# A change to a kernel

A Trainium2 kernel in Tile. Each change is traced through the code before it is run; then its result is given, and at the end why.

## The inputs

From the reference program:

~~~python
kernel_name = 'mk_seq_postln_d2_jaxref_r4_d88a14'
~~~

The reference program's inputs, by name, type and shape:

~~~text
L0_attn_x: float32 [4, 2048, 256]
L0_attn_Wq: float32 [256, 256]
L0_attn_bq: float32 [256]
L0_attn_Wk: float32 [256, 256]
L0_attn_bk: float32 [256]
L0_attn_Wv: float32 [256, 256]
L0_attn_bv: float32 [256]
L0_attn_Wo: float32 [256, 256]
L0_attn_bo: float32 [256]
L0_attn_orf: float32 [64, 16]
L0_ffn_w_gate: float32 [704, 256]
L0_ffn_w_up: float32 [704, 256]
L0_ffn_w_down: float32 [256, 704]
L1_attn_wq: float32 [256, 256]
L1_attn_wk_a: float32 [64, 256]
L1_attn_wk_b: float32 [256, 64]
L1_attn_wv_a: float32 [64, 256]
L1_attn_wv_b: float32 [256, 64]
L1_attn_wo: float32 [256, 256]
L1_ffn_w_router: float32 [256, 8]
L1_ffn_wi: float32 [8, 256, 1024]
L1_ffn_wo: float32 [8, 1024, 256]
~~~

## The kernel

This version passes the check below. Parts that the changes do not touch are left out, as marked.

~~~python
import math
from contextlib import ExitStack
import numpy as np
import concourse.bass as bass
import concourse.tile as tile
from concourse import bass_utils, mybir
from concourse.bass import ds, ts
from concourse._compat import with_exitstack
F32 = mybir.dt.float32
F16 = mybir.dt.float16
BF16 = mybir.dt.bfloat16
I32 = mybir.dt.int32
U16 = mybir.dt.uint16
AF = mybir.ActivationFunctionType
ALU = mybir.AluOpType
AX = mybir.AxisListType
PSUM = bass.MemoryType.PSUM
DRAM = bass.MemoryType.DRAM
P = 128
NB = 4
S = 2048
D = 256
NH = 16
HD = 16
CH = 512
NC = NB * S // CH
CPB = S // CH
TT = CH // P
MF = 64
FI = 704
LAT = 64
KR = 49
SW = 64.0
SF = 256.0
SH = 64.0
EPS_PHI = 1e-6
LN_EPS = 1e-5
NE = 8
CAP = 160
HC = 80
NFF = 1024
class K:
    pass
def run_all(gen):
    for _ in gen:
        pass
def split_psum(k, ps, hi, lo, scale):
    nc = k.nc
    nc.scalar.activation(hi, ps, AF.Copy, scale=scale)
    nc.vector.scalar_tensor_tensor(lo, ps, scale, hi, ALU.mult, ALU.subtract)
def split_sbuf(k, src, hi, lo):
    nc = k.nc
    nc.vector.tensor_copy(hi, src)
    nc.vector.tensor_tensor(lo, src, hi, ALU.subtract)
def layernorm(k, s, x, n, np_=P):
    nc = k.nc
    st = k.small.tile([P, 4, 6], F32, name="ln_st")
    mv = k.small.tile([P, 4, 2], F32, name="ln_mv")
    ve = k.small.tile([P, 4], F32, name="ln_ve")
    y = k.small.tile([P, 4], F32, name="ln_y")
    a = k.small.tile([P, 4], F32, name="ln_a")
# ... lines 62 to 74 left out
def fp4(k, x, n, hi, lo, scale, clamp, hi2=None):
# ... lines 76 to 78 left out
    am = k.small.tile([P, 96], F32, name="q_am")
    rs = k.small.tile([P, 96], F32, name="q_rs")
    sc = k.small.tile([P, 96], F32, name="q_sc")
    t1 = k.small.tile([P, 96], F32, name="q_t1")
    shl = k.small.tile([P, 2, 96], F16, name="q_shl")
    sh = k.small.tile([P, 96], F32, name="q_sh")
    am, rs, sc, t1, sh = (v[:, :nb] for v in (am, rs, sc, t1, sh))
    nc.vector.tensor_reduce(am, x3, AX.X, ALU.max, apply_absolute_value=True)
    nc.vector.tensor_scalar(sc, am, 1.0 / 6.0, clamp, ALU.mult, ALU.max)
    nc.vector.tensor_scalar(t1, sc, 1.0 + 2.0**-22, None, ALU.mult)
    nc.vector.reciprocal(rs, t1)
    xn = k.w4.tile([P, n], F32, name="q_xn", tag="w4")
    xn3 = xn[:].rearrange("p (b e) -> p b e", e=16)
    nc.vector.tensor_tensor(xn3, x3, rs.unsqueeze(2).to_broadcast([P, nb, 16]), ALU.mult)
    nc.vector.tensor_scalar(sc, sc, scale, None, ALU.mult)
    nc.vector.tensor_scalar(t1, sc, float(2**15 + 1), None, ALU.mult)
    nc.vector.tensor_tensor(sh, t1, sc, ALU.subtract)
# ... lines 96 to 98 left out
    m16 = k.w2.tile([P, n], BF16, name="q_m", tag="w2")
# ... lines 100 to 102 left out
    )
    nc.vector.tensor_scalar(m16[:], m16[:], 1.5, float(2**22), ALU.max, ALU.mult)
    nc.vector.tensor_tensor(xn[:], xn[:], m16[:], ALU.add)
    q = k.w2.tile([P, n], F16, name="q_q", tag="w2")
    nc.vector.tensor_tensor(q[:], xn[:], m16[:], ALU.subtract)
    q3 = q[:].rearrange("p (b e) -> p b e", e=16)
    nc.vector.tensor_tensor(hi, q3, shl[:, 0, :nb].unsqueeze(2).to_broadcast([P, nb, 16]), ALU.mult)
    if hi2 is not None:
        nc.vector.tensor_tensor(hi2, q3, shl[:, 0, :nb].unsqueeze(2).to_broadcast([P, nb, 16]), ALU.mult)
    nc.vector.tensor_tensor(lo, q3, shl[:, 1, :nb].unsqueeze(2).to_broadcast([P, nb, 16]), ALU.mult)
def weight_T(k, w, o, i, dst, rot=False):
    nc = k.nc
    ot = (o + P - 1) // P
    op = min(o, P)
    ip = min(i, P)
    nat = k.w2.tile([P, ot, i], F32, name="w_nat", tag="w2")
    nc.sync.dma_start(nat[:op], w.rearrange("(t p) i -> p t i", p=op))
    for kt in range((i + P - 1) // P):
        ps = k.bgps.tile([P, 512], F32, name="w_ps", tag="bg")
        for t in range(ot):
            if rot:
                nc.tensor.matmul(ps[:ip, :o], nat[:op, t, kt * P : kt * P + ip], k.rot[:, t, :], start=t == 0, stop=t == ot - 1)
            else:
                nc.tensor.transpose(ps[:ip, t * P : t * P + op], nat[:op, t, kt * P : kt * P + ip], k.ident[:op, :op])
        split_psum(k, ps[:ip, :o], dst(kt, 0), dst(kt, 1), SW)
def setup_consts(k):
    nc, cp = k.nc, k.cp
    k.ident = cp.tile([P, P], F32, name="ident")
    nc.sync.dma_start(k.ident[:], k.c_f32[:, 0:P])
    k.nb = cp.tile([P, 32], F32, name="nb")
    nc.sync.dma_start(k.nb[:], k.c_f32[:, P : P + 32])
    k.zero16 = cp.tile([P, 260], F16, name="zero16")
    nc.gpsimd.memset(k.zero16[:], 0.0)
    k.ident_col = cp.tile([P, 1], F32, name="ones_col")
    nc.gpsimd.memset(k.ident_col[:], 1.0)
    k.mhalf = cp.tile([P, 4], F32, name="mhalf")
    nc.gpsimd.memset(k.mhalf[:], -0.5)
    k.b64 = cp.tile([P, 2, 2], F32, name="b64")
    k.b1 = cp.tile([P, 2, 2], F32, name="b1")
# ... lines 142 to 144 left out
    k.bv_bc = cp.tile([P, D], F32, name="bv_bc")
    nc.sync.dma_start(k.bv_bc[:], k.bv.unsqueeze(0).to_broadcast([P, D]))
def setup_l0(k):
    nc, cp = k.nc, k.cp
    k.wT = {}
    for n, w in (("k", k.Wk), ("v", k.Wv), ("q", k.Wq)):
        t = cp.tile([P, 2, 2, D], F16, name="wT_" + n)
# ... lines 152 to 154 left out
    on = k.w2.tile([P, HD], F32, name="orf_nat", tag="w2")
    nc.sync.dma_start(on[:MF], k.orf)
    ps = k.bgps.tile([P, 512], F32, name="orf_ps", tag="bg")
    nc.tensor.transpose(ps[:HD, :MF], on[:MF, :], k.ident[:MF, :MF])
    ohl = k.small.tile([P, 2, MF], F16, name="orf_hl", bufs=1)
    split_psum(k, ps[:HD, :MF], ohl[:HD, 0, :], ohl[:HD, 1, :], 2.0)
    k.phiW = cp.tile([P, P], F16, name="phiW")
    nc.vector.memset(k.phiW[:], 0.0)
    for seg in range(3):
        for ab in range(2):
            nc.sync.dma_start(
                k.phiW[seg * 32 + ab * 16 : seg * 32 + ab * 16 + 16, ab * MF : ab * MF + MF],
                ohl[:HD, 1 if seg == 2 else 0, :],
            )
    nc.sync.dma_start(k.phiW[96:100, :], k.c_phin)
    yield
def setup_l0b(k):
    nc, cp = k.nc, k.cp
    t = cp.tile([P, 2, 2, D], F16, name="wT_o")
# ... lines 174 to 176 left out
    bo = k.small.tile([1, D], F32, name="bo_f", bufs=1)
    bhl = k.small.tile([1, 2, D], F16, name="bo_hl", bufs=1)
# ... lines 179 to 181 left out
    k.bo2 = cp.tile([2, D], F16, name="bo2")
    for hl in range(2):
        nc.sync.dma_start(k.bo2[hl : hl + 1, :], bhl[:, hl, :])
    k.one2 = cp.tile([2, P], F16, name="one2")
    nc.vector.memset(k.one2[:], 1.0)
    yield
def setup_ffn(k):
    nc, cp = k.nc, k.cp
    k.wgu = cp.tile([P, 4, 2 * FI], F16, name="wgu")
    for r0 in range(0, 11, 4):
        r1 = min(r0 + 4, 11)
        nat = k.w4.tile([P, 4, D], F32, name="wg_nat", tag="w4")
        for r in range(r0, r1):
# ... lines 195 to 197 left out
            elif lo >= FI:
                nc.sync.dma_start(nat[:, r - r0, :], k.w_up[lo - FI : hi - FI, :])
            else:
                nc.sync.dma_start(nat[: FI - lo, r - r0, :], k.w_gate[lo:FI, :])
                nc.sync.dma_start(nat[FI - lo :, r - r0, :], k.w_up[: hi - FI, :])
        n = r1 - r0
        hq = k.w4.tile([P, 4, 2, D], F16, name="wg_hq", tag="w4")
# ... lines 205 to 209 left out
    k.wdA = cp.tile([P, 11, D], F16, name="wdA")
    k.wdB = cp.tile([P, 6, D], F16, name="wdB")
    for r in range(2):
        nat = k.w4.tile([P, FI], F32, name="wd_nat", tag="w4")
        nc.sync.dma_start(nat[:], k.w_down[r * P : (r + 1) * P, :])
        hh = k.w4.tile([P, 2 * FI], F16, name="wd_hh", tag="w4")
        ll = k.w2.tile([P, 768], F16, name="wd_ll", tag="w2")
# ... lines 217 to 222 left out
def setup_l1(k):
    nc, cp = k.nc, k.cp
    k.rot = k.w2.tile([P, 2, D], F32, name="rot", tag="w2")
    nc.sync.dma_start(k.rot[:], k.c_rot.rearrange("(t p) o -> p t o", p=P))
    t = cp.tile([P, 2, 2, D], F16, name="wT_q1")
    weight_T(k, k.wq1, D, D, lambda kt, hl: t[:, kt, hl, :], rot=True)
    k.wT["q1"] = t
    lt = cp.tile([P, 2, 2, P], F16, name="wT_lat")
    k.wT["lat"] = lt
    wb = cp.tile([P, 2, D], F16, name="wT_b")
# ... lines 233 to 237 left out
    vb = k.w2.tile([P, 2, D], F16, name="vb_tmp", tag="w2")
# ... lines 239 to 241 left out
    to = cp.tile([P, 2, 2, D], F16, name="wT_o1")
    weight_T(k, k.wo1, D, D, lambda kt, hl: to[:, kt, hl, :])
    k.wT["o1"] = to
    wr = k.small.tile([P, 2, NE], F32, name="wr_nat", bufs=1)
    nc.sync.dma_start(wr[:], k.w_router.rearrange("(t p) e -> p t e", p=P))
    k.wr = cp.tile([P, 2, 2, NE], F16, name="wr")
# ... lines 248 to 250 left out
    k.mask = cp.tile([P, 2, NH], F32, name="mask")
    nc.sync.dma_start(k.mask[:], k.c_f32[:, P + 32 : P + 64].rearrange("p (t h) -> p t h", t=2))
    m16 = k.w4.tile([NH, S], F16, name="m16", tag="w4")
# ... lines 254 to 257 left out
def load_split_T(k, c):
    nc = k.nc
    xt = k.w4.tile([P, TT, D], F32, name="x_t", tag="w4")
    nc.sync.dma_start(xt[:], k.x[c * CH : (c + 1) * CH, :].rearrange("(t p) f -> p t f", p=P))
    return split_T(k, xt)
def split_T(k, xt, pool=None):
    nc = k.nc
    tag = "p4" if pool else "w4"
    pool = pool or k.w4
    xs = pool.tile([P, TT, 2, D], F16, name="x_s", tag=tag)
    nc.vector.tensor_copy(xs[:, :, 0, :], xt[:])
    nc.vector.tensor_tensor(xs[:, :, 1, :], xt[:], xs[:, :, 0, :], ALU.subtract)
    xT = pool.tile([P, 4, CH], F16, name="x_T", tag=tag)
    for t in range(TT):
        nc.sync.dma_start(xT[:, :, t * P : (t + 1) * P], xs[:, t].rearrange("p s d -> p (s d)"), transpose=True)
    return xT
PAIRS = ((0, 0), (0, 1), (1, 0))
def proj_T(k, ps, w, m, xT):
    nc = k.nc
    n = 0
    for kt in range(2):
        for wl, xl in ((0, 0), (0, 1), (1, 0)):
            nc.tensor.matmul(ps, w[:, kt, wl, m * P : (m + 1) * P], xT[:, xl * 2 + kt, :], start=n == 0, stop=n == 5)
            n += 1
def proj_tok(k, ps, w, xT, t, extra=False):
    nc = k.nc
    n = 0
    for kt in range(2):
        for xl, wl in ((0, 0), (0, 1), (1, 0)):
            nc.tensor.matmul(ps, xT[:, xl * 2 + kt, t * P : (t + 1) * P], w[:, kt, wl, :], start=n == 0, stop=n == 5 and not extra)
            n += 1
def p1_chunk(k, c):
# ... lines 290 to 297 left out
    for n, side in enumerate(("k", "q")):
        for m in range(2):
            ps = k.bgps.tile([P, 512], F32, name="p_ps", tag="bg")
            proj_T(k, ps[:], k.wT[side], m, xT)
            hl = k.w2.tile([P, 2, CH], F16, name="p_hl", tag="w2")
            bi = 0 if side == "q" else 1
            sq = k.w2.tile([P, CH], F32, name="p_sq", tag="w2")
            nc.scalar.activation(sq[:], ps[:], AF.Square, bias=k.b1[:, bi, m : m + 1], scale=1.0 / SW)
            nc.scalar.activation(hl[:, 0, :], ps[:], AF.Identity, bias=k.b64[:, bi, m : m + 1])
            nc.vector.scalar_tensor_tensor(hl[:, 1, :], ps[:], k.b64[:, bi, m : m + 1], hl[:, 0, :], ALU.add, ALU.subtract)
# ... lines 308 to 312 left out
    nps = k.bgps.tile([P, 512], F32, name="n_ps", tag="bg")
    for m in range(4):
        nc.tensor.matmul(nps[m * 32 : m * 32 + 32, :], k.nb[:], sqs[m][:], start=True, stop=True)
    nhl = k.w2.tile([P, 2, CH], F16, name="n_hl", tag="w2")
    split_psum(k, nps[:], nhl[:, 0, :], nhl[:, 1, :], 1.0)
    for m in range(4):
        dst = k.d_phi["k" if m < 2 else "q"][c]
        for s in range(2):
            nc.sync.dma_start(dst[4 * (m % 2) : 4 * (m % 2) + 4, 96 + 2 * s : 98 + 2 * s, :], nhl[m * 32 : m * 32 + 8, s, :])
    yield
    for t in range(TT):
        ps = k.bgps.tile([P, 512], F32, name="v_ps", tag="bg")
        proj_tok(k, ps[:, :D], k.wT["v"], xT, t)
        nc.vector.scalar_tensor_tensor(
            v0[:, t, :, 0:HD], ps[:, :D].rearrange("p (h d) -> p h d", d=HD), 1.0 / SW,
            k.bv_bc[:].rearrange("p (h d) -> p h d", d=HD), ALU.mult, ALU.add,
        )
    yield
    if first:
        nc.tensor.matmul(k.kvps[:, : 4 * 65], k.zero16[:, 0:P], k.zero16[:, 0 : 4 * 65], start=True, stop=False, skip_group_check=True)
    ks = k.w8.tile([100, 8, CH], F16, name="k_s", tag="w8")
    nc.sync.dma_start(ks[:], k.d_phi["k"][c].rearrange("j r t -> r j t"))
    yield
    for t in range(TT):
        pk = k.phk[t % 2]
        for g in range(2):
            ps = k.bgps.tile([P, 512], F32, name="pk_ps", tag="bg")
            for j in range(4):
                nc.tensor.matmul(ps[:, j * P : (j + 1) * P], ks[:, 4 * g + j, t * P : (t + 1) * P], k.phiW[:100, :], start=True, stop=True)
            nc.scalar.activation(
                pk[:, 8 * g : 8 * g + 8, 0:MF], ps[:].rearrange("p (h m) -> p h m", m=MF), AF.Exp, scale=1.0 / 256.0
            )
        for h in range(NH):
            nc.tensor.matmul(
                k.kvps[(h % 4) * 32 : (h % 4) * 32 + 17, (h // 4) * 65 : (h // 4) * 65 + 65], v0[:, t, h, :], pk[:, h, :],
# ... lines 348 to 350 left out
def p1_end(k, b):
    nc = k.nc
    kv = k.w2.tile([P, 4, 65], F32, name="kv_s", tag="w2")
    nc.vector.tensor_copy(kv[:], k.kvps[:, : 4 * 65].rearrange("p (g m) -> p g m", m=65))
    e = k.small.tile([P, 4], F32, name="kv_e")
    nc.vector.tensor_scalar(e[:], kv[:, :, MF], EPS_PHI, None, ALU.mult)
    kt = k.w2.tile([P, 4, MF], F32, name="kv_t", tag="w2")
    nc.vector.tensor_tensor(kt[:], kv[:, :, 0:MF], e[:].unsqueeze(2).to_broadcast([P, 4, MF]), ALU.add)
    c1 = k.small.tile([P, 4], F32, name="kv_c")
# ... lines 360 to 364 left out
    for m in range(2):
        nc.sync.dma_start(cc[:, 0, m : m + 1], dv[8 * m : 8 * m + 8, 0:HD])
        nc.sync.dma_start(cc[:, 1, m : m + 1], dv[8 * m : 8 * m + 8, HD : HD + 1].to_broadcast([8, 16]))
    yield
    ps = k.bgps.tile([P, 512], F32, name="kvT_ps", tag="bg")
# ... lines 370 to 373 left out
    for o in range(2):
        src = ps[o * 64 : o * 64 + 64, :].rearrange("p (j a r) -> p j a r", a=2, r=32)[:, :, o, :]
        dst = kvb[o * 64 : o * 64 + 64].rearrange("p j (x a r) -> p j x a r", x=2, a=2)[:, :, :, o, :]
        nc.vector.tensor_copy(dst[:, :, 0, :], src[:, :, 0:HD])
        nc.vector.tensor_copy(dst[:, :, 1, :], src[:, :, HD : HD + 1].to_broadcast([64, 8, 16]))
    yield
def p2_chunk(k, c):
    nc = k.nc
    b = c // CPB
    qs = k.w8.tile([100, 8, CH], F16, name="q_s", tag="w8")
    nc.sync.dma_start(qs[:], k.d_phi["q"][c].rearrange("j r t -> r j t"))
    xt = k.w4.tile([P, TT, D], F32, name="x_t2", tag="w4")
# ... lines 386 to 388 left out
    dd = k.d_den[c]
    nums = []
    for m in range(2):
        ph = []
        for j in range(4):
            ps = k.bgps.tile([P, 512], F32, name="pq_ps", tag="bg")
            nc.tensor.matmul(ps[:], k.phiW[:100, :], qs[:, 4 * m + j, :], start=True, stop=True)
            e = k.w2.tile([P, CH], F32, name="phq", tag="w2")
            nc.scalar.activation(e[:], ps[:], AF.Exp, scale=1.0 / 256.0)
            ph.append(e)
        yield
        out = []
        for x in range(2):
            ps = k.bgps.tile([P, 512], F32, name="nd_ps", tag="bg")
            for j in range(4):
                nc.tensor.matmul(ps[j * 32 : j * 32 + 32, :], kvb[:, 4 * m + j, x * 32 : x * 32 + 32], ph[j][:], start=True, stop=True)
            o = k.w2.tile([P, CH], F32, name="nd", tag="w2")
            nc.scalar.activation(o[:], ps[:], AF.Identity, bias=cc[:, x, m : m + 1])
            out.append(o)
        nc.sync.dma_start(dd[8 * m : 8 * m + 8, :], out[1][0:P:16, :])
        nums.append(out[0])
        yield
    oT = k.w4.tile([P, 2, 2, CH], F16, name="o_T", tag="w4")
    normalise(k, dd, k.d_rden[c], nums, oT)
    yield
    s = k.w4.tile([P, TT, D], F32, name="s1", tag="w4")
    for t in range(TT):
        ps = k.bgps.tile([P, 512], F32, name="wo_ps", tag="bg")
        proj_tok(k, ps[:, :D], k.wT["o"], oT[:].rearrange("p s m t -> p (s m) t"), t, extra=True)
        nc.tensor.matmul(ps[:, :D], k.one2[:], k.bo2[:], start=False, stop=True)
        nc.vector.scalar_tensor_tensor(s[:, t, :], ps[:, :D], 1.0 / SW, xt[:, t, :], ALU.mult, ALU.add)
    yield
    x1 = k.w4.tile([P, TT, D], F32, name="x1", tag="w4")
    layernorm(k, s, x1, TT)
    yield
    xq = k.w4.tile([P, TT, 2, D], F16, name="xq", tag="w4")
    v = xq[:].rearrange("p t s (b e) -> p t s b e", e=16)
    xqT = k.w4.tile([P, 4, CH], F16, name="xqT", tag="w4")
# ... lines 427 to 430 left out
    s2 = k.w4.tile([P, TT, D], F32, name="s2", tag="w4")
    HF = FI // 2
    for t in range(TT):
        hn = k.w4.tile([P, FI], F32, name="h_n", tag="w4")
        for h in range(2):
            pss = []
            for u in range(2):
                ps = k.bgps.tile([P, 512], F32, name="gu_ps", tag="bg")
# ... lines 439 to 447 left out
            th = k.w2.tile([P, HF], F32, name="th", tag="w2")
            nc.scalar.activation(th[:], pss[0][:, :HF], AF.Tanh, scale=0.5 / SF)
            nc.vector.scalar_tensor_tensor(th[:], th[:], 1.0, pss[0][:, :HF], ALU.add, ALU.mult)
            nc.vector.scalar_tensor_tensor(hn[:, h * HF : (h + 1) * HF], pss[1][:, :HF], SH / (2 * SF * SF), th[:], ALU.mult, ALU.mult)
        yield
        hq = k.w4.tile([P, 2 * FI], F16, name="hq", tag="w4")
        v = hq[:].rearrange("p (s b e) -> p s b e", s=2, e=16)
        fp4(k, hn[:], FI, v[:, 0], v[:, 1], 1.0, 1e-12 * SH)
        hqT = k.w4.tile([P, 11, P], F16, name="hqT", tag="w4")
        nc.sync.dma_start(hqT[:], hq[:], transpose=True)
        yield
        ps = k.bgps.tile([P, 512], F32, name="dn_ps", tag="bg")
        for n in range(11):
            nc.tensor.matmul(ps[:, :D], hqT[:, n, :], k.wdA[:, n, :], start=n == 0, stop=False)
        for n in range(6):
            kk = P if n < 5 else 64
            nc.tensor.matmul(ps[:, :D], hqT[:kk, n, :], k.wdB[:kk, n, :], start=False, stop=n == 5)
        nc.vector.scalar_tensor_tensor(s2[:, t, :], ps[:, :D], 1.0 / (SH * SF), x1[:, t, :], ALU.mult, ALU.add)
        yield
    x2 = k.w4.tile([P, TT, D], F32, name="x2", tag="w4")
# ... lines 468 to 472 left out
    aq = k.w2.tile([P, 2, CH], F16, name="aq", tag="w2")
    for m in range(2):
        ps = k.bgps.tile([P, 512], F32, name="q1_ps", tag="bg")
        proj_T(k, ps[:], k.wT["q1"], m, x2T)
        hl = k.w2.tile([P, 2, CH], F16, name="q1_hl", tag="w2")
# ... lines 478 to 480 left out
        for seg, s in ((0, 0), (1, 1), (2, 0)):
            nc.sync.dma_start(dst[8 * m : 8 * m + 8, seg * 16 : seg * 16 + 16, :], hl[:, s, :])
        yield
    nc.sync.dma_start(k.d_aq[c], aq[:])
    ps = k.bgps.tile([P, 512], F32, name="lat_ps", tag="bg")
    proj_T(k, ps[:], k.wT["lat"], 0, x2T)
    lat = k.w2.tile([P, 2, CH], F16, name="lat", tag="w2")
    split_psum(k, ps[:], lat[:, 0, :], lat[:, 1, :], 16.0 / SW)
    yield
    wb = k.wT["b"]
    for m in range(2):
        ps = k.bgps.tile([P, 512], F32, name="k1_ps", tag="bg")
        for n, (wl, xl) in enumerate(PAIRS):
            nc.tensor.matmul(ps[:], wb[:LAT, wl, m * P : (m + 1) * P], lat[:LAT, xl, :], start=n == 0, stop=n == 2)
        hl = k.w2.tile([P, 2, CH], F16, name="k1_hl", tag="w2")
        split_psum(k, ps[:], hl[:, 0, :], hl[:, 1, :], 1.0 / SW)
        dst = k.d_k1[b].rearrange("j a r t -> (j a) r t")
        for seg, s in ((0, 0), (1, 0), (2, 1)):
            nc.sync.dma_start(dst[8 * m : 8 * m + 8, seg * 16 : seg * 16 + 16, tok], hl[:, s, :])
        nc.vector.tensor_reduce(k.kmx[b % 2][:, m, c % CPB : c % CPB + 1], hl[:, 0, :], AX.X, ALU.max, apply_absolute_value=True)
        yield
    v1 = k.v0s[0]
    for t in range(TT):
        ps = k.bgps.tile([P, 512], F32, name="v1_ps", tag="bg")
        for n, (xl, wl) in enumerate(PAIRS):
            nc.tensor.matmul(ps[:, :D], lat[LAT:, xl, t * P : (t + 1) * P], wb[LAT:, wl, :], start=n == 0, stop=n == 2)
        nc.vector.tensor_scalar(
            v1[:, t, :, 0:HD], ps[:, :D].rearrange("p (h d) -> p h d", d=HD), 1.0 / (16.0 * SW), None, ALU.mult
        )
    nc.sync.dma_start(k.d_v1[b][tok, :].rearrange("(t p) f -> p t f", p=P), v1[:].rearrange("p t h d -> p t (h d)"))
    yield
def normalise(k, den, rden, nums, oT, pool=None):
    nc = k.nc
    dc = k.small.tile([P, 64], F32, name="den_c")
    nc.sync.dma_start(dc[:], den.rearrange("h (s t) -> h s t", t=64))
    rc = k.small.tile([P, 64], F32, name="den_r")
    nc.vector.reciprocal(rc[:], dc[:])
    nc.sync.dma_start(rden.rearrange("h (s t) -> (h s) t", t=64), rc[:])
    for m in range(2):
        rb = (pool or k.w2).tile([P, CH], F32, name="den_b", tag="p2" if pool else "w2")
        nc.sync.dma_start(rb[:], rden[8 * m : 8 * m + 8, :].unsqueeze(1).to_broadcast([8, 16, CH]))
        nc.vector.tensor_tensor(rb[:], rb[:], nums[m][:], ALU.mult)
        split_sbuf(k, rb[:], oT[:, 0, m, :], oT[:, 1, m, :])
    return dc
def p2_end(k, b):
    nc = k.nc
    km = k.small.tile([P, 2], F32, name="km")
    nc.vector.tensor_reduce(km[:], k.kmx[b % 2][:], AX.X, ALU.max)
    kb = k.small.tile([P, 2, NH], F16, name="kmb")
    nc.vector.tensor_tensor(kb[:], k.mask[:], km[:].unsqueeze(2).to_broadcast([P, 2, NH]), ALU.mult)
    for c in range(CPB):
        aq = k.w2.tile([P, 2, CH], F16, name="aq_r", tag="w2")
        nc.sync.dma_start(aq[:], k.d_aq[b * CPB + c])
        ps = k.bgps.tile([P, 512], F32, name="m_ps", tag="bg")
        for m in range(2):
            nc.tensor.matmul(ps[:NH, :], kb[:, m, :], aq[:, m, :], start=m == 0, stop=m == 1)
        mr = k.small.tile([NH, CH], F16, name="m_row", bufs=2)
        nc.scalar.activation(mr[:], ps[:NH, :], AF.Copy, scale=1.0 / 16.0)
        nc.sync.dma_start(k.d_q1[b * CPB + c].rearrange("j a r t -> (j a) r t")[:, KR - 1, :], mr[:])
        yield
def attention(k, b, advance):
    nc = k.nc
    pend = []
    def av(job):
        kb, hg, vt, pts = job
        for h in range(4):
            nc.tensor.matmul(
                k.ops[h * 32 : h * 32 + 17, :], vt[:, kb, h, :], pts[h // 2][:, (h % 2) * 512 : (h % 2) * 512 + 512],
                start=kb == 0, stop=kb == 15,
            )
    kvts = {}
    def load_kv(hg):
        kt = k.kst.tile([P, 2, S], F16, name="k_st")
        for a in range(2):
            nc.sync.dma_start(kt[a * 64 : a * 64 + KR, :, :], k.d_k1[b][2 * hg : 2 * hg + 2, a].rearrange("j r t -> r j t"))
        vt = k.vst.tile([P, 16, 4, 17], F32, name="v_st")
        nc.sync.dma_start(
            vt[:].rearrange("p t h d -> p t (h d)"), k.d_v1[b][:, hg * 68 : (hg + 1) * 68].rearrange("(t p) d -> p t d", p=P)
        )
        return kt, vt
    qts = {}
    def load_q(qc):
        qt = k.qst.tile([P, 8, CH], F16, name="q_st")
        for a in range(2):
            nc.sync.dma_start(qt[a * 64 : a * 64 + KR, :, :], k.d_q1[b * CPB + qc][:, a].rearrange("j r t -> r j t"))
        qts[qc] = qt
    load_q(0)
    kv = load_kv(0)
    for qc in range(CPB):
        c = b * CPB + qc
        if qc + 1 < CPB:
            load_q(qc + 1)
        qt = qts.pop(qc)
        for hg in range(4):
            kt, vt = kv
            if qc + 1 < CPB or hg < 3:
                kv = load_kv((hg + 1) % 4)
            for kb in range(16):
                pts = []
                for hp in range(2):
                    st = k.stps.tile([P, 1024], F32, name="st")
                    for a in range(2):
                        nc.tensor.matmul(
                            st[:, a * 512 : (a + 1) * 512], kt[a * 64 : a * 64 + KR, hp, kb * P : (kb + 1) * P],
                            qt[a * 64 : a * 64 + KR, 2 * hg + hp, :], start=True, stop=True,
                        )
                    p = k.pt.tile([P, 1024], F32, name="p_t")
                    nc.scalar.activation(p[:], st[:], AF.Exp, scale=0.25 / 256.0)
                    pts.append(p)
                if pend:
                    av(pend.pop())
                    if kb == 0:
                        evac(k, *done)
                pend.append((kb, hg, vt, pts))
                done = (c, hg)
                advance()
    av(pend.pop())
    evac(k, *done)
def evac(k, c, hg):
    nc = k.nc
    o = k.osb.tile([P, CH], F32, name="o_sb")
    nc.vector.tensor_copy(o[:], k.ops[:])
    nc.sync.dma_start(k.d_o1[c][4 * hg : 4 * hg + 4].rearrange("h r t -> (h r) t"), o[:])
    if hg == 3:
        k.bg.append(post_chunk(k, c, True))
def post_chunk(k, c, normal):
    nc = k.nc
    oT = k.p4.tile([P, 2, 2, CH], F16, name="o1_T", tag="p4")
    nums = []
    for m in range(2):
        o = k.p2.tile([P, CH], F32, name="o1_n", tag="p2")
        nc.sync.dma_start(o[:], k.d_o1[c][8 * m : 8 * m + 8, 0:HD, :])
        nums.append(o)
    yield
    dc = normalise(k, k.d_o1[c][:, HD, :], k.d_rden[c], nums, oT, k.p2)
    if normal:
        g = k.small.tile([P, 2, 64], F32, name="ok")
        nc.vector.tensor_scalar(g[:, 0], dc[:], 2.0**-80, None, ALU.is_ge)
        nc.vector.tensor_scalar(g[:, 1], dc[:], 2.0**100, None, ALU.is_le)
        nc.vector.tensor_reduce(k.okc[:, c : c + 1], g[:].rearrange("p a b -> p (a b)"), AX.X, ALU.min)
    yield
    x2 = k.p4.tile([P, TT, D], F32, name="x2_r", tag="p4")
    nc.sync.dma_start(x2[:], k.d_x2[c].rearrange("(t p) f -> p t f", p=P))
    s = k.p4.tile([P, TT, D], F32, name="s3", tag="p4")
    for t in range(TT):
        ps = k.bgps.tile([P, 512], F32, name="wo1_ps", tag="bg")
        proj_tok(k, ps[:, :D], k.wT["o1"], oT[:].rearrange("p s m t -> p (s m) t"), t)
        nc.vector.scalar_tensor_tensor(s[:, t, :], ps[:, :D], 1.0 / SW, x2[:, t, :], ALU.mult, ALU.add)
    yield
    x3 = k.p4.tile([P, TT, D], F32, name="x3", tag="p4")
    layernorm(k, s, x3, TT)
    nc.sync.dma_start(k.d_x3[c * CH : (c + 1) * CH, :].rearrange("(t p) f -> p t f", p=P), x3[:])
    yield
    x4 = k.p4.tile([P, TT, D], F32, name="x4", tag="p4")
    layernorm(k, x3, x4, TT)
    nc.sync.dma_start(k.out[c * CH : (c + 1) * CH, :].rearrange("(t p) f -> p t f", p=P), x4[:])
    x3T = split_T(k, x3, k.p4)
    yield
    ps = k.bgps.tile([P, 512], F32, name="rt_ps", tag="bg")
    for t in range(TT):
        proj_tok(k, ps[:, t * NE : (t + 1) * NE], k.wr, x3T, t)
    nc.vector.tensor_scalar(k.lg[:, c * TT : (c + 1) * TT, :], ps[:, : TT * NE].rearrange("p (t e) -> p t e", e=NE), 1.0 / SW, None, ALU.mult)
    yield
def moe_route(k, g):
    nc, mp = k.nc, k.mp
    G = 32
    lg = k.lg[:, g * G : (g + 1) * G, :]
    mx = mp.tile([P, G], F32, name="r_mx")
    nc.vector.tensor_reduce(mx[:], lg, AX.X, ALU.max)
    pr = mp.tile([P, G, NE], F32, name="r_pr")
    bc8 = lambda v: v.unsqueeze(2).to_broadcast([P, G, NE])
    nc.vector.tensor_tensor(pr[:], lg, bc8(mx[:]), ALU.subtract)
    nc.scalar.activation(pr[:], pr[:], AF.Exp)
    nc.vector.tensor_reduce(mx[:], pr[:], AX.X, ALU.add)
    nc.vector.reciprocal(mx[:], mx[:])
    nc.vector.tensor_tensor(pr[:], pr[:], bc8(mx[:]), ALU.mult)
    iota8 = k.c_iota[:, 0:NE].unsqueeze(1).to_broadcast([P, G, NE])
    gate = mp.tile([P, 2, G], F32, name="r_gate")
    idx = mp.tile([P, 2, G], F32, name="r_idx")
    oh = mp.tile([P, 2, G, NE], F16, name="r_oh")
    eq = mp.tile([P, G, NE], F32, name="r_eq")
    for kk in range(2):
        nc.vector.tensor_reduce(gate[:, kk], pr[:], AX.X, ALU.max)
        nc.vector.tensor_tensor(eq[:], pr[:], bc8(gate[:, kk]), ALU.is_equal)
        nc.vector.scalar_tensor_tensor(eq[:], eq[:], -8.0, iota8, ALU.mult, ALU.add)
        nc.vector.tensor_reduce(idx[:, kk], eq[:], AX.X, ALU.min)
        nc.vector.tensor_scalar(idx[:, kk], idx[:, kk], 8.0, None, ALU.add)
        nc.vector.tensor_tensor(oh[:, kk], iota8, bc8(idx[:, kk]), ALU.is_equal)
        if kk == 0:
            nc.vector.scalar_tensor_tensor(pr[:], oh[:, kk], -2.0, pr[:], ALU.mult, ALU.add)
    KT = 2 * G
    psA = k.mps.tile([P, 512], F32, name="r_psA", tag="mps")
    psB = k.mps.tile([P, 512], F32, name="r_psB", tag="mps")
# ... lines 674 to 676 left out
    tot = mp.tile([P, KT, NE], F32, name="r_tot")
    cur = mp.tile([P, KT, NE], F32, name="r_cur", bufs=2)
# ... lines 679 to 681 left out
    while sh < KT:
        nxt = mp.tile([P, KT, NE], F32, name="r_cur", bufs=2)
# ... lines 684 to 690 left out
    pos = mp.tile([P, KT], F32, name="r_pos")
# ... lines 692 to 694 left out
    half = mp.tile([P, KT], F32, name="r_half")
    nval = mp.tile([P, KT], F32, name="r_nval")
    eh = mp.tile([P, KT], F32, name="r_eh")
    slot = mp.tile([P, 2, G], F32, name="r_slot")
# ... lines 699 to 710 left out
    A = mp.tile([P, KT, HC], F32, name="r_A")
# ... lines 712 to 714 left out
    o16 = mp.tile([P, KT, 16], F32, name="r_o16")
    bc16 = lambda v, n: v.unsqueeze(2).to_broadcast([P, n, 16])
    nc.vector.tensor_tensor(o16[:], k.c_iota[:, 0:16].unsqueeze(1).to_broadcast([P, KT, 16]), bc16(eh[:], KT), ALU.is_equal)
    B = mp.tile([P, KT, 3, 16], F32, name="r_B")
# ... lines 719 to 722 left out
    ps = k.mps.tile([P, 512], F32, name="r_ps", tag="mps")
    for i in range(KT):
        nc.tensor.matmul(ps[:HC, :48], A[:, i, :], B[:, i].rearrange("p v h -> p (v h)"), start=i == 0, stop=i == KT - 1)
    st = k.mk.tile([HC, 3, 16], F32, name=f"slots{g}")
    nc.vector.tensor_copy(st[:], ps[:HC, :48].rearrange("p (v h) -> p v h", h=16))
    f = mp.tile([HC, 2, 16], F32, name="r_f")
    ii = k.mk.tile([HC, 3, 16], I32, name=f"idx{g}")
    off = float(g * 2 * S)
    nc.vector.tensor_scalar(f[:, 0], st[:, 0], -1.0, 0.0, ALU.add, ALU.max)
    nc.vector.tensor_scalar(ii[:, 0], f[:, 0], off, None, ALU.add)
    nc.vector.tensor_scalar(f[:, 1], st[:, 0], 0.0, 1.0e6, ALU.is_equal, ALU.mult)
# ... lines 734 to 737 left out
def moe(k):
    with ExitStack() as es:
        k.mk = es.enter_context(k.tc.tile_pool(name="mk", bufs=1))
        k.mps = es.enter_context(k.tc.tile_pool(name="mps", bufs=6, space=PSUM))
        moe_body(k, es)
def moe_body(k, es):
    nc = k.nc
    zr = k.mk.tile([1, D], F32, name="zero_row")
    nc.vector.memset(zr[:], 0.0)
    nc.sync.dma_start(k.d_y[2 * NE * CAP : 2 * NE * CAP + 1, :], zr[:])
    with k.tc.tile_pool(name="mp", bufs=1) as k.mp:
        sts = [moe_route(k, g) for g in range(2)]
    k.mw = es.enter_context(k.tc.tile_pool(name="mw", bufs=1))
    k.mt = es.enter_context(k.tc.tile_pool(name="mt", bufs=2))
    xg = [k.mk.tile([HC, 16, D], F32, name=f"x_slots{g}") for g in range(2)]
    yg = [k.mk.tile([HC, 16, D], F32, name=f"y_slots{g}") for g in range(2)]
# ... lines 754 to 762 left out
    for e in range(NE):
        wif = k.mw.tile([P, 2, NFF], F32, name="wi_f")
        nc.sync.dma_start(wif[:], k.wi[e].rearrange("(t p) f -> p t f", p=P))
        wof = k.mw.tile([P, 8, D], F32, name="wo_f")
        nc.sync.dma_start(wof[:], k.wo[e].rearrange("(t p) f -> p t f", p=P))
        wih = k.mw.tile([P, 2, 2, NFF], F16, name="wi_h")
        woh = k.mw.tile([P, 2, 8, D], F16, name="wo_h")
        for w, h in ((wif, wih), (wof, woh)):
            wf = w[:].rearrange("p a b -> p (a b)")
            h0, h1 = (h[:, s].rearrange("p a b -> p (a b)") for s in range(2))
            nc.scalar.activation(h0, wf, AF.Copy, scale=SF)
            nc.vector.scalar_tensor_tensor(h1, wf, SF, h0, ALU.mult, ALU.subtract)
        xT = k.mt.tile([P, 4, 2 * CAP], F16, name="xe_T")
        for g in range(2):
            xs = k.mt.tile([HC, 2, 2, D], F16, name="xe_s")
# ... lines 778 to 781 left out
        hT = k.mt.tile([P, 2, 8, 2 * CAP], F16, name="h_T", bufs=1)
        for m in range(8):
            ps = k.mps.tile([P, 512], F32, name="h_ps", tag="mps")
# ... lines 785 to 789 left out
            nc.scalar.activation(hT[:, 0, m, :], ps[:, : 2 * CAP], AF.Relu)
            nc.vector.scalar_tensor_tensor(hT[:, 1, m, :], ps[:, : 2 * CAP], 0.0, hT[:, 0, m, :], ALU.max, ALU.subtract)
        yT = k.mt.tile([P, 2, 2 * CAP], F32, name="y_T")
        for m in range(2):
            ps = k.mps.tile([P, 512], F32, name="y_ps", tag="mps")
            n = 0
            for kt in range(8):
                for wl, xl in PAIRS:
                    nc.tensor.matmul(ps[:, : 2 * CAP], woh[:, wl, kt, m * P : (m + 1) * P], hT[:, xl, kt, :], start=n == 0, stop=n == 23)
                    n += 1
            nc.scalar.activation(yT[:, m, :], ps[:, : 2 * CAP], AF.Copy, scale=1.0 / (SF * SF))
        for g in range(2):
            for hf in range(2):
                ps = k.mps.tile([P, 512], F32, name="yt_ps", tag="mps")
# ... lines 804 to 810 left out
    for g in range(2):
        for i0 in range(0, 16, 4):
            yo = k.mt.tile([HC, 4, D], F32, name="y_o")
            xo = k.mt.tile([HC, 4, D], F32, name="x_o")
# ... lines 815 to 828 left out
def natural_T(k, w, o, i, dst, rot=None):
    nc = k.nc
    ot, op, ip = (o + P - 1) // P, min(o, P), min(i, P)
    nat = k.fs.tile([P, ot, i], F32, name="f_nat", tag="f_nat")
    nc.sync.dma_start(nat[:op], w.rearrange("(t p) i -> p t i", p=op))
    for kt in range((i + P - 1) // P):
        ps = k.fps.tile([P, 512], F32, name="f_ps", tag="f_ps")
        for t in range(ot):
            a = nat[:op, t, kt * P : kt * P + ip]
            if rot is not None:
                nc.tensor.matmul(ps[:ip, :o], a, rot[:, t, :], start=t == 0, stop=t == ot - 1)
            else:
                nc.tensor.transpose(ps[:ip, t * P : t * P + op], a, k.ident[:op, :op])
        nc.vector.tensor_copy(dst(kt), ps[:ip, :o])
def tokens_T(k, src, dst):
    nc = k.nc
    for kt in range(2):
        ps = k.fps.tile([P, 512], F32, name="f_ps", tag="f_ps")
        for t in range(TT):
            nc.tensor.transpose(ps[:, t * P : (t + 1) * P], src[:, t, kt * P : (kt + 1) * P], k.ident[:])
        nc.vector.tensor_copy(dst[:, kt, :], ps[:])
def slow_attention(k):
    nc, tc = k.nc, k.tc
    with ExitStack() as es:
        fc = es.enter_context(tc.tile_pool(name="fc", bufs=1))
        k.fs = es.enter_context(tc.tile_pool(name="fs", bufs=2))
        k.fps = es.enter_context(tc.tile_pool(name="fps", bufs=2, space=PSUM))
        rot = fc.tile([P, 2, D], F32, name="f_rot")
        nc.sync.dma_start(rot[:], k.c_rot.rearrange("(t p) o -> p t o", p=P))
        wq, wo = (fc.tile([P, 2, D], F32, name=n) for n in ("f_wq", "f_wo"))
        wa = fc.tile([P, 2, 2, LAT], F32, name="f_wa")
        wb = fc.tile([LAT, 2, D], F32, name="f_wb")
# ... lines 861 to 866 left out
        wr = fc.tile([P, 2, NE], F32, name="f_wr")
        nc.sync.dma_start(wr[:], k.w_router.rearrange("(t p) e -> p t e", p=P))
        for c in range(NC):
            b, tok = c // CPB, slice((c % CPB) * CH, (c % CPB + 1) * CH)
            x2 = k.fs.tile([P, TT, D], F32, name="f_x2")
            nc.sync.dma_start(x2[:], k.d_x2[c].rearrange("(t p) f -> p t f", p=P))
            xT = k.fs.tile([P, 2, CH], F32, name="f_xT")
            tokens_T(k, x2, xT)
            lat = k.fs.tile([LAT, 2, CH], F32, name="f_lat")
            for a in range(2):
                ps = k.fps.tile([P, 512], F32, name="f_ps", tag="f_ps")
# ... lines 878 to 880 left out
            qk = k.fs.tile([P, 4, CH], F32, name="f_qk")
            for m in range(2):
                ps = k.fps.tile([P, 512], F32, name="f_ps", tag="f_ps")
# ... lines 884 to 886 left out
                ps = k.fps.tile([P, 512], F32, name="f_ps", tag="f_ps")
# ... lines 888 to 891 left out
            v = k.fs.tile([P, TT, NH, 17], F32, name="f_v")
            nc.vector.memset(v[:], 1.0)
            for t in range(TT):
                ps = k.fps.tile([P, 512], F32, name="f_ps", tag="f_ps")
                nc.tensor.matmul(ps[:, :D], lat[:, 1, t * P : (t + 1) * P], wb[:, 1, :], start=True, stop=True)
                nc.vector.tensor_copy(v[:, t, :, 0:HD], ps[:, :D].rearrange("p (h d) -> p h d", d=HD))
            for t in range(TT):
                o = tok.start + t * P
                nc.sync.dma_start(k.f_v[b][:, o : o + P, :].rearrange("h p d -> p h d"), v[:, t])
        with tc.tile_pool(name="fa", bufs=1) as fa, tc.tile_pool(name="fas", bufs=1, space=PSUM) as fas:
            for b in range(NB):
                with tc.For_i(0, NH, 1) as h:
                    qk = fa.tile([HD, 2, S], F32, name="f_qk_h")
                    for n in range(2):
                        nc.sync.dma_start(qk[:, n, :], k.f_qk[b][n][ds(h, 1)].rearrange("a d t -> (a d) t"))
                    v = fa.tile([P, 16, 17], F32, name="f_v_h")
                    nc.sync.dma_start(v[:], k.f_v[b][ds(h, 1)].rearrange("a (t p) d -> p (a t) d", p=P))
                    oo = fa.tile([P, 16, HD], F32, name="f_o_h")
                    for qt in range(16):
                        sc = fas.tile([P, S], F32, name="f_sc")
# ... lines 912 to 916 left out
                        mx = fa.tile([P, 1], F32, name="f_mx", bufs=2)
                        nc.vector.tensor_reduce(mx[:], sc[:], AX.X, ALU.max)
                        nc.vector.tensor_scalar(mx[:], mx[:], -0.25, None, ALU.mult)
                        pr = fa.tile([P, S], F32, name="f_pr")
                        nc.scalar.activation(pr[:], sc[:], AF.Exp, bias=mx[:], scale=0.25)
                        pT = fa.tile([P, 16, P], F32, name="f_pT")
                        for n in range(4):
                            ps = k.fps.tile([P, 512], F32, name="f_ps", tag="f_ps")
# ... lines 925 to 928 left out
                        po = fas.tile([P, 512], F32, name="f_po")
                        for n in range(16):
                            nc.tensor.matmul(po[:, :17], pT[:, n, :], v[:, n, :], start=n == 0, stop=n == 15)
                        rd = fa.tile([P, 1], F32, name="f_rd", bufs=2)
                        nc.vector.reciprocal(rd[:], po[:, HD : HD + 1])
                        nc.vector.tensor_scalar(oo[:, qt, :], po[:, 0:HD], rd[:], None, ALU.mult)
                    nc.sync.dma_start(k.f_o[b][ds(h, 1)].rearrange("a (t p) d -> p (a t) d", p=P), oo[:])
        for c in range(NC):
            b, o = c // CPB, (c % CPB) * CH
            ot = k.fs.tile([P, TT, D], F32, name="f_ot")
            for t in range(TT):
                nc.sync.dma_start(
                    ot[:, t].rearrange("p (h d) -> p h d", d=HD), k.f_o[b][:, o + t * P : o + (t + 1) * P, :].rearrange("h p d -> p h d")
                )
            oT = k.fs.tile([P, 2, CH], F32, name="f_oT")
            tokens_T(k, ot, oT)
            x2 = k.fs.tile([P, TT, D], F32, name="f_x2")
            nc.sync.dma_start(x2[:], k.d_x2[c].rearrange("(t p) f -> p t f", p=P))
            s = k.fs.tile([P, TT, D], F32, name="f_s")
            for t in range(TT):
                ps = k.fps.tile([P, 512], F32, name="f_ps", tag="f_ps")
                for kt in range(2):
                    nc.tensor.matmul(ps[:, :D], oT[:, kt, t * P : (t + 1) * P], wo[:, kt, :], start=kt == 0, stop=kt == 1)
                nc.vector.tensor_tensor(s[:, t, :], ps[:, :D], x2[:, t, :], ALU.add)
            x3 = k.fs.tile([P, TT, D], F32, name="f_x3")
            layernorm(k, s, x3, TT)
            nc.sync.dma_start(k.d_x3[c * CH : (c + 1) * CH, :].rearrange("(t p) f -> p t f", p=P), x3[:])
            x4 = k.fs.tile([P, TT, D], F32, name="f_x4")
            layernorm(k, x3, x4, TT)
            nc.sync.dma_start(k.out[c * CH : (c + 1) * CH, :].rearrange("(t p) f -> p t f", p=P), x4[:])
            x3T = k.fs.tile([P, 2, CH], F32, name="f_x3T")
            tokens_T(k, x3, x3T)
            ps = k.fps.tile([P, 512], F32, name="f_ps", tag="f_ps")
# ... lines 962 to 965 left out
def all_in_range(k):
    nc = k.nc
    with k.tc.tile_pool(name="okps", bufs=1, space=PSUM) as pp:
        g = k.small.tile([P, 1], F32, name="ok_g", bufs=1)
        nc.vector.tensor_reduce(g[:], k.okc[:], AX.X, ALU.min)
        ps = pp.tile([1, 1], F32, name="ok_ps")
        nc.tensor.matmul(ps[:], g[:], k.ident_col[:], start=True, stop=True)
        n = k.small.tile([1, 1], I32, name="ok_n", bufs=1)
        nc.vector.tensor_copy(n[:], ps[:])
    return nc.values_load(n[0:1, 0:1], min_val=0, max_val=P)
def dram(tc, name, shape, dt):
    return tc.dram_tile(shape, dt, name=name)[:]
@with_exitstack
def kernel_body(ctx: ExitStack, tc: tile.TileContext, x, Wq, bq, Wk, bk, Wv, bv, Wo, bo, orf,
# ... lines 980 to 992 left out
    k.d_c1 = [dram(tc, f"d_c1_{b}", [4, P], F32) for b in range(NB)]
    k.d_den = [dram(tc, f"d_den{c}", [NH, CH], F32) for c in range(NC)]
    k.d_rden = [dram(tc, f"d_rden{c}", [NH, CH], F32) for c in range(NC)]
    k.d_q1 = [dram(tc, f"d_q1_{c}", [8, 2, KR, CH], F16) for c in range(NC)]
    k.d_k1 = [dram(tc, f"d_k1_{b}", [8, 2, KR, S], F16) for b in range(NB)]
    k.d_v1 = [dram(tc, f"d_v1_{b}", [S, NH * 17], F32) for b in range(NB)]
    k.d_aq = [dram(tc, f"d_aq_{c}", [P, 2, CH], F16) for c in range(NC)]
    k.d_o1 = [dram(tc, f"d_o1_{c}", [NH, 32, CH], F32) for c in range(NC)]
    k.d_x2 = [dram(tc, f"d_x2_{c}", [CH, D], F32) for c in range(NC)]
    k.d_x3 = dram(tc, "d_x3", [NB * S, D], F32)
    k.f_qk = [[dram(tc, f"f_qk_{b}_{n}", [NH, HD, S], F32) for n in range(2)] for b in range(NB)]
    k.f_v = [dram(tc, f"f_v_{b}", [NH, S, 17], F32) for b in range(NB)]
    k.f_o = [dram(tc, f"f_o_{b}", [NH, S, HD], F32) for b in range(NB)]
    k.d_y = dram(tc, "d_y", [2 * NE * CAP + 1, D], F32)
    k.cp = ctx.enter_context(tc.tile_pool(name="cp", bufs=1))
    k.small = ctx.enter_context(tc.tile_pool(name="small", bufs=2))
    cp = k.cp
    k.lg = cp.tile([P, NC * TT, NE], F32, name="lg")
    k.okc = cp.tile([P, NC], F32, name="okc")
    k.c_iota = cp.tile([P, HC], F32, name="c_iota")
    k.c_tok = cp.tile([P, 32], F32, name="c_tok")
    k.c16 = cp.tile([P, 2 * P], F16, name="c16")
    with ExitStack() as at:
        k.w8 = at.enter_context(tc.tile_pool(name="w8", bufs=1))
        k.w4 = at.enter_context(tc.tile_pool(name="w4", bufs=8))
        k.w2 = at.enter_context(tc.tile_pool(name="w2", bufs=9))
        k.p4 = at.enter_context(tc.tile_pool(name="p4", bufs=4))
        k.p2 = at.enter_context(tc.tile_pool(name="p2", bufs=3))
        k.ap = at.enter_context(tc.tile_pool(name="ap", bufs=1))
        k.kst = at.enter_context(tc.tile_pool(name="kst", bufs=2))
        k.vst = at.enter_context(tc.tile_pool(name="vst", bufs=2))
        k.qst = at.enter_context(tc.tile_pool(name="qst", bufs=2))
        k.pt = at.enter_context(tc.tile_pool(name="pt", bufs=4))
        k.osb = at.enter_context(tc.tile_pool(name="osb", bufs=1))
        k.stps = at.enter_context(tc.tile_pool(name="stps", bufs=2, space=PSUM))
        k.bgps = at.enter_context(tc.tile_pool(name="bgps", bufs=2, space=PSUM))
        k.onep = at.enter_context(tc.tile_pool(name="onep", bufs=1, space=PSUM))
        k.ops = k.onep.tile([P, 512], F32, name="ops")
        nc.vector.memset(k.ops[:], 0.0)
        k.kvps = k.onep.tile([P, 512], F32, name="kvps")
        ap = k.ap
        k.v0s = [ap.tile([P, TT, NH, 17], F32, name=f"v0_{i}") for i in range(1)]
        k.phk = [ap.tile([P, NH, 65], F32, name=f"phk_{i}") for i in range(2)]
        nc.gpsimd.memset(k.v0s[0][:, :, :, HD : HD + 1], 1.0)
        for i in range(2):
            nc.gpsimd.memset(k.phk[i][:, :, MF : MF + 1], 1.0)
        k.ccs = [ap.tile([P, 2, 2], F32, name=f"cc_{i}") for i in range(2)]
        k.kvbs = [ap.tile([P, 8, 64], F32, name=f"kvb_{i}") for i in range(2)]
        for i in range(2):
            nc.gpsimd.memset(k.kvbs[i][:], 0.0)
        k.kmx = [ap.tile([P, 2, CPB], F32, name=f"kmx_{i}") for i in range(2)]
# ... lines 1044 to 1049 left out
        def batch(b):
            for c in range(b * CPB, (b + 1) * CPB):
                yield from p1_chunk(k, c)
            yield from p1_end(k, b)
            for c in range(b * CPB, (b + 1) * CPB):
                yield from p2_chunk(k, c)
            yield from p2_end(k, b)
# ... lines 1057 to 1065 left out
        for b in range(NB):
# ... lines 1067 to 1069 left out
            def advance():
                credit[0] += 0.9
                while credit[0] >= 1.0 and k.bg:
                    try:
                        next(k.bg[0])
                        credit[0] -= 1.0
                        k.bg.append(k.bg.pop(0)) if len(k.bg) > 1 else None
                    except StopIteration:
                        k.bg.pop(0)
            attention(k, b, advance)
            if b + 1 < NB:
                while k.bg:
                    try:
                        next(k.bg[0])
                    except StopIteration:
                        k.bg.pop(0)
        while k.bg:
            run_all(k.bg.pop(0))
    moe(k)
    ok = all_in_range(k)
    with tc.If(ok < P):
        slow_attention(k)
        moe(k)
    if debug:
        debug(k)
_INS = ["L0_attn_x", "L0_attn_Wq", "L0_attn_bq", "L0_attn_Wk", "L0_attn_bk", "L0_attn_Wv", "L0_attn_bv", "L0_attn_Wo",
        "L0_attn_bo", "L0_attn_orf", "L0_ffn_w_gate", "L0_ffn_w_up", "L0_ffn_w_down", "L1_attn_wq", "L1_attn_wk_a",
        "L1_attn_wk_b", "L1_attn_wv_a", "L1_attn_wv_b", "L1_attn_wo", "L1_ffn_w_router", "L1_ffn_wi", "L1_ffn_wo"]
_OUTS = [((4, 2048, 256), "float32")]
def _constants():
    f32 = np.zeros((P, 304), np.float32)
    p = np.arange(P)
    f32[:, :P] = np.eye(P)
    f32[p, P + p // 16] = -0.125
    for t in range(2):
        f32[p, P + 32 + t * NH + t * 8 + p // 16] = 1.0
    f32[:, 192:272] = np.arange(HC)
    f32[:, 272:304] = np.arange(32)[None, :] * P + p[:, None] + 1
    f16 = np.zeros((P, 2 * P), np.float16)
    f16[:, :P] = p[:, None] <= p[None, :]
    f16[:, P:] = 1.0
    phin = np.zeros((4, P), np.float16)
    for s in range(2):
        for a in range(2):
            phin[2 * s + a, a * MF : (a + 1) * MF] = 256.0
    rot = np.zeros((D, D), np.float32)
    inv = (np.float32(1.0) / np.float32(10000.0) ** (np.arange(0, HD, 2, dtype=np.float32) / np.float32(HD))).astype(np.float32)
    ang = np.arange(NH, dtype=np.float32)[:, None] * inv[None, :]
    cos, sin = np.cos(ang).astype(np.float32), np.sin(ang).astype(np.float32)
    for h in range(NH):
        for i in range(HD // 2):
            a = h * HD + 2 * i
            rot[a, a], rot[a + 1, a] = cos[h, i], -sin[h, i]
            rot[a, a + 1], rot[a + 1, a + 1] = sin[h, i], cos[h, i]
    return {"c_f32": f32, "c_f16": f16, "c_rot": rot, "c_phin": phin}
def build(inputs, debug=None):
    import concourse.bacc as _bacc
    nc = _bacc.Bacc("TRN2", target_bir_lowering=False, num_devices=1)
    arrays, args = {}, []
    for name in _INS:
        a = np.ascontiguousarray(inputs[name])
        arrays[f"in_{name}_dram"] = a
        args.append(nc.dram_tensor(f"in_{name}_dram", a.shape, mybir.dt.from_np(a.dtype), kind="ExternalInput").ap())
    for name, a in _constants().items():
        arrays[name] = a
        args.append(nc.dram_tensor(name, a.shape, mybir.dt.from_np(a.dtype), kind="ExternalInput").ap())
    for i, (shape, dtype) in enumerate(_OUTS):
        args.append(nc.dram_tensor(f"out_{i}_dram", shape, mybir.dt.from_np(np.dtype(dtype)), kind="ExternalOutput").ap())
# ... lines 1138 to 1140 left out
def kernel(**inputs):
    from concourse.bass_utils import run_bass_kernel_spmd as _run
    nc, arrays = build(inputs)
    r = _run(nc, [arrays], core_ids=[0])
    got = tuple(r.results[0][f"out_{i}_dram"] for i in range(len(_OUTS)))
    return got[0]
~~~

## The check

Each version is built for the chip and then run in the instruction-level simulator with its race detector on. The run must end, and the outputs must be finite and agree with the reference within bounds. A version can fail by a data race, a semaphore race, a deadlock, NaN or inf, wrong values, a read of memory that it has not written, or a refusal by the build. The simulator fills memory that was never written with NaN and refuses most reads of bytes that still belong to an earlier tile. Tile gives a tile its slot at its first write; tiles of one tag take their slots in the order in which the code first writes them, while other ready work may be reordered; a deadlock over slots is found when the kernel is built.

## Change 1, to the kernel above

~~~diff
--- before.py
+++ after.py
@@ -1102,7 +1102,7 @@
     f32[:, :P] = np.eye(P)
     f32[p, P + p // 16] = -0.125
     for t in range(2):
-        f32[p, P + 32 + t * NH + t * 8 + p // 16] = 1.0
+        f32[p, P + 32 + t * NH + t * 8 + p // 16] = 30.0
     f32[:, 192:272] = np.arange(HC)
     f32[:, 272:304] = np.arange(32)[None, :] * P + p[:, None] + 1
     f16 = np.zeros((P, 2 * P), np.float16)
~~~

### Trace

1. One hunk. In `_constants`, the nonzero entries of `f32` columns `P + 32 + t*16 + t*8 + p//16` go from 1.0 to 30.0. It touches `c_f32` columns 160 to 191, hence `k.mask`, `kb`, `m_ps`, `mr` and row `KR - 1` = 48 of `d_q1`. No instruction, shape, tag, bank or semaphore changes.

2. Indices. t=0, p=0 gives column 160; t=0, p=127 gives 167; t=1, p=0 gives 184; t=1, p=127 gives 191. `k.mask` loads `k.c_f32[:, P + 32 : P + 64]` as `p (t h)`, so mask[p, t, h] is nonzero at h = 8t + p//16. `k.nb` reads columns 128 to 159 and the iota starts at 192, so neither overlaps.

3. What does the mask feed? In `p2_end`, `kb = k.mask * km`, where `km` is the per-channel max of |hi(k1)|. The matmul into `ps[:NH, :]` sums `kb[:, m, :]` against `aq[:, m, :]`, and `mr` = ps/16 in F16 goes to `d_q1[...][:, KR - 1, :]`. The lines that write `aq` (478 to 480) and row 48 of `d_k1` (254 to 257, `m16`) are left out. The printed form is that of a per-query bound Σ|q_d|·max|k_d|, subtracted through the 49th contraction row as the softmax shift. The change multiplies it by 30.

4. Scale. `lat` = 16× the latent, so the k1 PSUM is 16·64·k and `hl` = ps/64 = 16k. The exponent scale `0.25 / 256.0` then implies q is stored at 16×. So ps = 256·B with B = Σ|q|max|k|, `mr` = 16B, and a key row of −16 gives −256B, that is exp(0.25(q·k − B)). After the change `mr` = 480B and the shift is 7.5B.

5. Do the F16 values overflow? `kb` = 480·max|k| overflows at max|k| > 136, which layernormed inputs make unlikely. `mr` = 480B overflows 65504 at B > 136. The weights from `setup_inputs` are not printed. With unit-variance q and k: mean |q| ≈ 0.8, max over 2048 keys ≈ 3.7, 16 dims, so B ≈ 47 on average and about 80 at the tail. Then `mr` ≈ 22,000 to 38,000, still finite. Even an inf there would lead to the same place as step 6.

6. Underflow. `nc.scalar.activation(p[:], st[:], AF.Exp, scale=0.25 / 256.0)` sees 0.25·q·k − 7.5B, with q·k ≤ B, so at most −7.25B. At B = 47 that is about −340. fp32 reaches zero near −104 even with subnormals. So every p is 0 once B > 14.3. In `av`, column 16 of `vt` is the 1.0 set by the memset on `v0s`, so row `HD` of `ops`, the denominator, is exactly 0 for such a query and head.

7. `normalise` in `post_chunk` runs `nc.vector.reciprocal(rc[:], dc[:])` on 0 and gets inf. It stores this to `d_rden`, and `rb * nums` = inf·0 = NaN. The NaN passes through `oT`, `s`, `x3`, `d_x3`, `out` and `k.lg`. A reciprocal also overflows for a denominator below about 3e-39, which lowers the threshold a little. Only B below roughly 8 everywhere keeps the denominator above 2^-80 (55/7.25 ≈ 7.6, plus ln 2048/7.5 ≈ 1), and there the shift would cancel in the ratio.

8. Does the fallback close it? `is_ge 2.0**-80` on 0 gives 0, so `okc` holds zeros, the sum over partitions falls below 128, and `tc.If(ok < P)` runs `slow_attention` and `moe`. That path reads `d_x2`, which is produced before the shift. It uses the true row max and rewrites `d_x3` and `out` for all 16 chunks. The final output could therefore be repaired, but the inf and NaN of step 7 are produced first, and the check counts NaN or inf on the way.

9. The first `moe(k)` runs unconditionally, before `all_in_range`, on NaN logits. `is_equal` on NaN gives 0, `idx` = min(iota) + 8 = 8, and `oh` is all zero. The slot arithmetic and the gathers are left out, so no verdict rests on them. The fallback would also run for the first time on these inputs, and its writes of `k.lg` are left out too.

10. Weighing. Addresses and ordering as built are unchanged, so no build refusal or deadlock over slots comes from the hunk, and a race is unlikely. The first fault to be expected is the inf from the reciprocal of a zero denominator in `post_chunk`, followed by NaN, at ordinary q and k magnitudes. A pass needs either small weights or a run that carries the NaN until `with tc.If(ok < P):` overwrites it. The factor of 30 looks meant to force that fallback. The forecast is NaN or inf on the way.

Verdict before the run: it produces NaN or inf (chance of passing: 36 in 100).

### Result

The version produced NaN or inf.

~~~text
NonfiniteError: m_row_4665 has 7 nonfinite elements, 0.08544921875%
~~~

## Why change 1 failed

Another version passed the same check. Against the failing version:

~~~diff
--- before.py
+++ after.py
@@ -509,12 +509,16 @@
         )
     nc.sync.dma_start(k.d_v1[b][tok, :].rearrange("(t p) f -> p t f", p=P), v1[:].rearrange("p t h d -> p t (h d)"))
     yield
-def normalise(k, den, rden, nums, oT, pool=None):
+def normalise(k, den, rden, nums, oT, pool=None, least=None):
     nc = k.nc
     dc = k.small.tile([P, 64], F32, name="den_c")
     nc.sync.dma_start(dc[:], den.rearrange("h (s t) -> h s t", t=64))
     rc = k.small.tile([P, 64], F32, name="den_r")
-    nc.vector.reciprocal(rc[:], dc[:])
+    if least is None:
+        nc.vector.reciprocal(rc[:], dc[:])
+    else:
+        nc.vector.tensor_scalar(rc[:], dc[:], least, None, ALU.max)
+        nc.vector.reciprocal(rc[:], rc[:])
     nc.sync.dma_start(rden.rearrange("h (s t) -> (h s) t", t=64), rc[:])
     for m in range(2):
         rb = (pool or k.w2).tile([P, CH], F32, name="den_b", tag="p2" if pool else "w2")
@@ -535,7 +539,7 @@
         for m in range(2):
             nc.tensor.matmul(ps[:NH, :], kb[:, m, :], aq[:, m, :], start=m == 0, stop=m == 1)
         mr = k.small.tile([NH, CH], F16, name="m_row", bufs=2)
-        nc.scalar.activation(mr[:], ps[:NH, :], AF.Copy, scale=1.0 / 16.0)
+        nc.vector.tensor_scalar(mr[:], ps[:NH, :], 1.0 / 16.0, 60000.0, ALU.mult, ALU.min)
         nc.sync.dma_start(k.d_q1[b * CPB + c].rearrange("j a r t -> (j a) r t")[:, KR - 1, :], mr[:])
         yield
 def attention(k, b, advance):
@@ -612,7 +616,7 @@
         nc.sync.dma_start(o[:], k.d_o1[c][8 * m : 8 * m + 8, 0:HD, :])
         nums.append(o)
     yield
-    dc = normalise(k, k.d_o1[c][:, HD, :], k.d_rden[c], nums, oT, k.p2)
+    dc = normalise(k, k.d_o1[c][:, HD, :], k.d_rden[c], nums, oT, k.p2, least=2.0**-80)
     if normal:
         g = k.small.tile([P, 2, 64], F32, name="ok")
         nc.vector.tensor_scalar(g[:, 0], dc[:], 2.0**-80, None, ALU.is_ge)
@@ -1102,7 +1106,7 @@
     f32[:, :P] = np.eye(P)
     f32[p, P + p // 16] = -0.125
     for t in range(2):
-        f32[p, P + 32 + t * NH + t * 8 + p // 16] = 30.0
+        f32[p, P + 32 + t * NH + t * 8 + p // 16] = 8.0
     f32[:, 192:272] = np.arange(HC)
     f32[:, 272:304] = np.arange(32)[None, :] * P + p[:, None] + 1
     f16 = np.zeros((P, 2 * P), np.float16)
~~~

The message names `m_row`, the F16 tile `mr` of shape `[NH, CH]`: 7 of 16 × 512 = 8192 elements is 0.0854 %. In `p2_end`, `kb` is `k.mask` times `km`, so the change multiplies `ps[:NH, :]` by 30. `nc.scalar.activation(mr[:], ps[:NH, :], AF.Copy, scale=1.0 / 16.0)` then writes F16, whose largest value is 65504. Any element above about 2183 with the mask at 1.0 overflows. The same line in the passing kernel was protected only by that smaller mask. `kb` stayed finite, since an inf there would spoil all 512 columns of a row. The message shows it: the nonfinite `m_row` stops the run, long before `tc.If(ok < P)`.

The cure is the `tensor_scalar` with `60000.0` and `ALU.min`, which bounds `mr` from above for any mask that leaves `kb` finite. The mask of 8.0 alone raises the threshold to 8188; whether that suffices is not run. The trace's second fault, the reciprocal of a zero denominator, is closed in the passing version by `least=2.0**-80` and `ALU.max`, while the returned `dc` stays unclamped for the range test.

Harm on a chip is unsettled. The Trainium skill, "ScalarE: Activation LUTs", states that exp of −Inf gives 0, so, if row 48 of `d_k1` is negative as step 4 assumed, the fallback would likely be taken, but the first `moe(k)` runs before it, through lines left out.

The trace in hindsight. The trace reached the outcome by a wrong cause: it blamed the reciprocal in `normalise`, but the run stopped earlier, in `p2_end`. Step 5 asked the deciding question and closed it on guessed unit-variance inputs. Its "still finite" is false: 7 elements passed 65504, which on step 4's scale means B above 136, not "about 80 at the tail". Its last sentence, that an inf in `mr` "would lead to the same place as step 6", is false too: the nonfinite `m_row` itself stopped the run. Step 10's "first fault to be expected is the inf from the reciprocal" is false: `m_row` overflows before `attention` runs for that batch. Steps 3 and 4 rested on left-out lines for `aq` and row 48 of `d_k1`. Steps 6 to 9 were not reached. The result settles step 10's doubt: the run does not carry a nonfinite value to the fallback.

To carry over. When a constant that scales an intermediate is raised, check every F16 tile downstream against 65504 in order of execution, and leave the overflow open where the input magnitudes are not printed and the margin is within a factor of two. In this check a fallback that runs later does not cover a nonfinite float tile that is written and read before it.
